# A change to a kernel

A Trainium2 kernel in raw Bass. Each change is traced through the code before it is run; then its result is given, and at the end why.

## The inputs

From the reference program:

~~~python
kernel_name = 'mk_adaln_d2_jaxref_r8_fe24c0'
~~~

The reference program's inputs, by name, type and shape:

~~~text
L0_attn_x: float32 [4, 1024, 128]
L0_attn_W_attn: float32 [128, 384]
L0_attn_b_attn: float32 [384]
L0_attn_W_proj: float32 [128, 128]
L0_attn_b_proj: float32 [128]
L0_ffn_gate_w: float32 [8, 128]
L0_ffn_experts_gate_up: float32 [8, 352, 128]
L0_ffn_experts_down: float32 [8, 128, 176]
L0_ffn_shared_gate_w: float32 [352, 128]
L0_ffn_shared_up_w: float32 [352, 128]
L0_ffn_shared_down_w: float32 [128, 352]
L0_ffn_shared_expert_gate_w: float32 [1, 128]
L0_c: float32 [4, 128]
L0_wmod: float32 [128, 768]
L1_attn_in_W: float32 [128, 128]
L1_attn_in_b: float32 [128]
L1_attn_log_dt: float32 [128]
L1_attn_C: float32 [128, 32, 2]
L1_attn_log_A_real: float32 [128, 32]
L1_attn_A_imag: float32 [128, 32]
L1_attn_D_skip: float32 [128]
L1_attn_glu_W: float32 [256, 128]
L1_attn_glu_b: float32 [256]
L1_attn_out_W: float32 [128, 128]
L1_attn_out_b: float32 [128]
L1_ffn_Wg: float32 [8, 128]
L1_ffn_W1: float32 [8, 352, 128]
L1_ffn_W2: float32 [8, 352, 128]
L1_ffn_W3: float32 [8, 128, 352]
L1_c: float32 [4, 128]
L1_wmod: float32 [128, 768]
~~~

## The kernel

This version passes the check below. Parts that the changes do not touch are left out, as marked.

~~~python
from contextlib import ExitStack
import numpy as np
import concourse.bass as bass
from concourse import mybir
F32 = mybir.dt.float32
BF16 = mybir.dt.bfloat16
U32 = mybir.dt.uint32
ALU = mybir.AluOpType
ACT = mybir.ActivationFunctionType
AX = mybir.AxisListType
P = 128
NB, T, C = 4, 1024, 128
TOK = NB * T
NT = TOK // P
TPB = T // P
ST = 512
NH, HD = 16, 8
HQ = 4
# ... lines 19 to 21 left out
KR = TERMS * HD
# ... lines 23 to 31 left out
def semaphore_of(nc, phase, name):
    s = phase.enter_context(nc.semaphore(name))
    phase.callback(nc.sync.sem_clear, s)
    return s
def after(eng, sem, n):
    if not (isinstance(n, int) and n <= 0):
        eng.wait_ge(sem, n)
# ... lines 39 to 47 left out
class Work:
    pass
class Chain:
    def __init__(self, eng, sem, base=0):
        self.eng, self.sem, self.base, self.n = eng, sem, base, 0
    def __call__(self, ins):
        self.n += 1
        ins.then_inc(self.sem, 1)
        self.eng.wait_ge(self.sem, self.base + self.n)
def batch_statistics(nc, link, w, b):
    v, st, s = nc.vector, w.bnst, slice(b * TPB, (b + 1) * TPB)
    for t in range(b * TPB, (b + 1) * TPB):
        ins = v.bn_stats(st[:, t, :], w.x[:, t, :])
    link(ins)
    v.tensor_tensor(w.mean[:, s], st[:, s, 1], st[:, s, 4], ALU.add)
    v.tensor_tensor(w.t0[:, s], st[:, s, 1], st[:, s, 4], ALU.subtract)
    link(v.tensor_tensor(w.t1[:, s], st[:, s, 2], st[:, s, 5], ALU.add))
    v.tensor_scalar(w.mean[:, s], w.mean[:, s], 0.5, None, ALU.mult)
    v.tensor_tensor(w.t0[:, s], w.t0[:, s], w.t0[:, s], ALU.mult)
    link(v.tensor_scalar(w.t1[:, s], w.t1[:, s], 1.0 / C, EPS, ALU.mult, ALU.add))
    return v.scalar_tensor_tensor(out=w.t1[:, s], in0=w.t0[:, s], scalar=0.25, in1=w.t1[:, s], op0=ALU.mult, op1=ALU.add)
def front_phase(nc, w, d, m):
    with ExitStack() as ctx:
        sb = lambda n, s, t=F32: ctx.enter_context(nc.sbuf_tensor(n, s, t))
        ps = lambda n, s, t=F32: ctx.enter_context(nc.psum_tensor(n, s, t))
        sem = lambda n: semaphore_of(nc, ctx, n)
        NS = 2 * NB
# ... lines 75 to 98 left out
        st_step, var_done, root_done, shifted = sem("st_step"), sem("var_done"), sem("root_done"), sem("shifted")
# ... lines 100 to 104 left out
        with nc.Block() as block:
            @block.sync
            def _(sp):
# ... lines 108 to 126 left out
                sp.dma_start(w.bv[:], d.b_attn[2 * C:].rearrange("(o c) -> o c", o=1).to_broadcast([P, C])).then_inc(bv_in, 16)
# ... lines 128 to 134 left out
                sp.dma_start(w.bo[:], d.b_proj.rearrange("(o c) -> o c", o=1).to_broadcast([P, C])).then_inc(cst_in, 16)
# ... lines 136 to 174 left out
            def _(dve):
# ... lines 176 to 178 left out
                def statistics(b):
                    dve.wait_ge(x_in[b], 16)
                    batch_statistics(nc, link, w, b).then_inc(var_done, 1)
                def shifts(b):
                    dve.wait_ge(root_done, b + 1)
                    t = tiles_of(b)
                    link(v.reciprocal(w.rstd[:, t], w.t1[:, t]))
                    v.scalar_tensor_tensor(out=shift[:, t], in0=w.mean[:, t], scalar=-1.0, in1=w.rstd[:, t], op0=ALU.mult,
                                           op1=ALU.mult).then_inc(shifted, 1)
# ... lines 188 to 268 left out
            def _(act):
                def root(b):
                    act.wait_ge(var_done, b + 1)
                    of_batch = w.t1[:, b * TPB:(b + 1) * TPB]
                    nc.scalar.activation(of_batch, of_batch, ACT.Sqrt).then_inc(root_done, 1)
# ... lines 274 to 392 left out
OPENING = [0, 3]
# ... lines 394 to 396 left out
PBUF = [0, 1, 2, 3, 0, 1, 2, 0, 1, 3]
# ... lines 398 to 405 left out
NTI = len(TITEMS)
LAST = [max(m for m, units in enumerate(TITEMS) if any(c == cc for cc, u in units)) for c in range(NCH)]
# ... lines 408 to 412 left out
NS = len(SITEMS)
# ... lines 414 to 417 left out
def _ring():
    before = [("s", 0, n) for n in range(NS)] + [("s", 1, 0), ("s", 1, 1), (MAXT, 0, 0), ("s", 1, 2)]
    out = {(t, m): [] for t in range(NQUAD + 1) for m in range(NTI)}
    for t in range(1, NQUAD):
        for n in range(3 if t == 1 else 0, NS):
            at = place_of(t, n)
            out[at // NTI, at % NTI].append(("s", t, n))
        at = place_of(t, NS - 1) + 3
# ... lines 426 to 437 left out
PAIR = 2 * T
# ... lines 439 to 445 left out
def load_quad(sp, w, d, t):
    b, quad, buf = t // NQ, t % NQ, w.qk[t % 4]
    row = 0
    for n, rows in enumerate((3, 2, 1)):
        for side, term, step in ((0, n, 0), (1, 0, C * T)):
            for s in range(2):
                at = b * (3 * C * T) + quad * (HD * HQ * T) + (side * NB * 3 + term) * (C * T) + s * PAIR
# ... lines 453 to 456 left out
def attention_phase(nc, w, d):
    with ExitStack() as ctx:
        sb = lambda n, s, t=F32: ctx.enter_context(nc.sbuf_tensor(n, s, t))
        ps = lambda n, s, t=F32: ctx.enter_context(nc.psum_tensor(n, s, t))
        sem = lambda n: semaphore_of(nc, ctx, n)
# ... lines 462 to 496 left out
        with nc.Block() as block:
            @block.gpsimd
            def _(pool):
# ... lines 500 to 511 left out
                def residual(b):
                    if b == 0:
                        pool.wait_ge(gate_in, 16)
                    nc.gpsimd.tensor_tensor(gated_bias[:, b], w.gate[:, 0, b], w.bo[:], ALU.mult).then_inc(bias_gated, 1)
# ... lines 516 to 533 left out
            def _(sp):
                def max_to_rows(t):
                    sp.wait_ge(s_free, MAX_AT[t])
                    for s in range(2):
                        for r in range(2):
                            at = 64 * s + KR + r
# ... lines 540 to 560 left out
            def _(pe):
# ... lines 562 to 636 left out
                def after_item(t, m):
                    for c in range(NCH):
                        at = NTI * t + m - LAST[c] - (4 if c in OPENING else 3)
# ... lines 640 to 652 left out
            def _(act):
# ... lines 654 to 656 left out
                for t in range(NQUAD):
                    for m, units in enumerate(TITEMS):
# ... lines 659 to 664 left out
                        at = PBUF[c] * HQ + u
# ... lines 666 to 715 left out
def project_phase(nc, w, d):
    with ExitStack() as ctx:
        sb = lambda n, s, t=F32: ctx.enter_context(nc.sbuf_tensor(n, s, t))
        ps = lambda n, s, t=F32: ctx.enter_context(nc.psum_tensor(n, s, t))
        sem = lambda n: semaphore_of(nc, ctx, n)
# ... lines 721 to 724 left out
        po = ps("po", [P, 2, ST])
        y_in, y_tr, y_T, o_ps, o_step, x_done = sem("y_in"), sem("y_tr"), sem("y_T"), sem("o_ps"), sem("o_step"), sem("x_done")
        with nc.Block() as block:
# ... lines 728 to 737 left out
            def _(pe):
# ... lines 739 to 745 left out
                def project(b, u):
# ... lines 747 to 751 left out
                    ins.then_inc(o_ps, 1)
                staged(pe, 2 * NB, (0, transpose), (1, project))
            @block.vector
            def _(dve):
# ... lines 756 to 760 left out
                def residual(b, u):
                    s = 2 * b + u
                    dve.wait_ge(o_ps, s + 1)
# ... lines 764 to 766 left out
                    xs = w.x[:, bass.ds(b * TPB + u * 4, 4), :]
                    nc.vector.tensor_tensor(xs, xs, o[u][:], ALU.add).then_inc(x_done, 1)
# ... lines 769 to 777 left out
EMPTY = NE * RTILES
XROWS = (EMPTY + NE) * P
# ... lines 780 to 782 left out
def weights_parts(nc, w, d, layer, ctx, banks_of, freed):
# ... lines 784 to 788 left out
    sem = lambda n: semaphore_of(nc, ctx, f"{n}_w{layer}")
# ... lines 790 to 797 left out
    def load(sp, e):
        if e == NE:
            u, srcs, dn_src = WB, (d.sg, d.su), d.sd
        else:
            u, srcs, dn_src = e % WB, [a[e] for a in ups], down[e]
            if e >= WB:
                sp.wait_ge(w_tr, place(e - WB) + 1)
        if layer == 0 and e < NE:
            sp.wait_ge(zeroed, 1)
            sp.dma_start(rows[u][:, 0:2], srcs[0].rearrange("(k r) c -> r k c", k=2)[0:P]).then_inc(w_in[u], 16)
            sp.dma_start(rows[u][0:48, 2], srcs[0][I + P:2 * I]).then_inc(w_in[u], 16)
            sp.dma_start(rows[u][64:112, 2], srcs[0][P:I]).then_inc(w_in[u], 16)
        else:
            for k, src in enumerate(srcs):
                sp.dma_start(rows[u][:, k], src.rearrange("(n p) c -> p n c", p=R)).then_inc(w_in[u], 16)
        sp.dma_start(dn[u][:, 0:dn_src.shape[1]], dn_src).then_inc(w_in[u], 16)
# ... lines 814 to 841 left out
        ins = nc.scalar.copy(dst[0:cs[0], 0:len(full), :], bank[0:cs[0], 0:len(full) * C].rearrange("p (m c) -> p m c", c=C))
# ... lines 843 to 845 left out
    def clear(pool):
# ... lines 847 to 851 left out
def route_parts(nc, w, d, layer, ctx, bank):
    NR = NE + 1 if layer == 0 else NE
# ... lines 854 to 867 left out
    sem = lambda n: semaphore_of(nc, ctx, f"{n}_{layer}")
# ... lines 869 to 892 left out
    r_in, r_tr, r_step = sem("r_in"), sem("r_tr"), sem("r_step")
    var_done, root_done, h_done, tr_done, hT_done, h_kept = (sem("var_done"), sem("root_done"), sem("h_done"),
# ... lines 895 to 941 left out
    def tail(sp, e):
        if e == 0:
            sp.wait_ge(tails_set, 1)
        at = sp.value_load(w.tail[0:1, e:e + 1], min_val=0, max_val=XROWS - P)
        sp.dma_start(d.xg[layer][bass.ds(at, P), :], w.empty[:, e]).then_inc(tails_out, 16)
    def gpsimd_part(pool):
        if layer == 0:
            clear_rows(pool)
        for k in range(2):
            nc.gpsimd.iota(w.h[k][:, :, C:C + 1].bitcast(U32), pattern=[[P, NT], [0, 1]], base=k * TOK,
                           channel_multiplier=1).then_inc(ids_set, 1)
        pool.wait_ge(ids_set, 2)
    def scatter(pool, n):
# ... lines 955 to 959 left out
        nc.gpsimd.indirect_dma_start(out=d.xg[layer], out_offset=bass.IndirectOffsetOnAxis(ap=w.slot[:, k, t:t + 1], axis=0),
                                     in_=w.h[k][:, t, :], in_offset=None).then_inc(scattered[b], 16)
    link = Chain(nc.vector, r_step)
    def tables(dve, wave):
# ... lines 964 to 967 left out
        got = count[:, wave]
        if last:
            link(v.tensor_tensor(off[:], got, first_row[:], ALU.add))
            v.tensor_copy(w.tail[:], off[:]).then_inc(tails_set, 1)
            dve.wait_ge(tails_set, 1)
        link(v.tensor_scalar(nt[:], got, 63.5 if last else -63.5, 1.0 / P, ALU.add, ALU.mult))
# ... lines 974 to 982 left out
        link(v.tensor_tensor_scan(out=off[:], data0=w.iota[:, 1:2].to_broadcast([P, NE]), data1=nt[:], initial=0.0,
# ... lines 984 to 986 left out
        link(v.tensor_tensor(ge[:, 0:n], iota.rearrange("p (i o) -> p i o", o=1).to_broadcast([P, n, NE]),
                             off[:].rearrange("p (o e) -> p o e", o=1).to_broadcast([P, n, NE]), ALU.is_ge))
        v.tensor_tensor(jump[:, 0:n], ge[:, 0:n], skip[:].rearrange("p (o e) -> p o e", o=1).to_broadcast([P, n, NE]), ALU.mult)
# ... lines 990 to 995 left out
        link(v.tensor_tensor(digits, digits, w.octal[:].rearrange("p (o j) -> p o j", o=1).to_broadcast([P, n // UN, UN]), ALU.mult))
# ... lines 997 to 1008 left out
    def vector_part(dve):
        v = nc.vector
        weight = lambda k, b: w.h[k][:, tiles_of(b), C + 1:C + 2].rearrange("p t o -> p (t o)")
        def statistics(b):
            batch_statistics(nc, link, w, b).then_inc(var_done, 1)
        def rows(b):
            dve.wait_ge(root_done, b + 1)
            link(v.reciprocal(w.rstd[:, tiles_of(b)], w.t1[:, tiles_of(b)]))
            for u in range(2):
# ... lines 1018 to 1023 left out
                link(v.tensor_tensor(h, h, w.modr[:, 2 * layer + 1, b:b + 1, :].to_broadcast([P, 4, C]), ALU.mult))
                v.tensor_tensor(h, h, w.modr[:, 2 * layer, b:b + 1, :].to_broadcast([P, 4, C]), ALU.add).then_inc(h_done, 1)
        def experts_of(b):
# ... lines 1027 to 1033 left out
            if layer == 0:
                v.tensor_tensor(ex[:, s, :], top[:, s, :], top[:, s, 0:1].to_broadcast([P, TPB, 8]), ALU.subtract).then_inc(sub_done, 1)
# ... lines 1036 to 1039 left out
            eb = w.iota[:, 0:NE].rearrange("p (e o) -> p e o", o=1).to_broadcast([P, NE, TPB])
            for k in range(2):
                of_k = idf[:, s, k:k + 1].rearrange("p t o -> p o t").to_broadcast([P, NE, TPB])
# ... lines 1043 to 1051 left out
        def places(b):
# ... lines 1053 to 1064 left out
            ins = v.tensor_tensor(row[:], rank_ps.rearrange("p (e t) -> p e t", e=NE),
                                  first_row[:].rearrange("p (e o) -> p e o", o=1).to_broadcast([P, NE, TPB]), ALU.add)
# ... lines 1067 to 1087 left out
        statistics(0)
# ... lines 1089 to 1091 left out
        statistics(1)
# ... lines 1093 to 1095 left out
        for b in range(NB):
# ... lines 1097 to 1102 left out
            if b + 1 < NB:
                if b + 2 < NB:
                    statistics(b + 2)
# ... lines 1106 to 1113 left out
    def scalar_part(act):
        def root(b):
            act.wait_ge(var_done, b + 1)
            nc.scalar.activation(w.t1[:, tiles_of(b)], w.t1[:, tiles_of(b)], ACT.Sqrt).then_inc(root_done, 1)
# ... lines 1118 to 1138 left out
        def shared_out(s):
            act.wait_ge(d_ps, M * (s + 1))
            for j in range(4):
                t = 4 * s + j
                ins = nc.scalar.activation(w.sh[:, t, :], pd[:, s % 2, j * C:(j + 1) * C], ACT.Copy, scale=w.shw[:, t:t + 1])
# ... lines 1144 to 1170 left out
    def tensor_part(pe):
# ... lines 1172 to 1178 left out
        def logits(s):
# ... lines 1180 to 1182 left out
            for j in range(4):
                at = (4 * u + j) * NR
                ins = nc.tensor.matmul(logits_ps[:, at:at + NR], hT[:, s % HB, j * C:(j + 1) * C], w.rt[:], start=True, stop=True)
# ... lines 1186 to 1243 left out
    made = Work()
    made.sync, made.gpsimd, made.vector, made.scalar, made.tensor = sync_part, gpsimd_part, vector_part, scalar_part, tensor_part
    made.scatter, made.tables, made.tail, made.tails_out = scatter, tables, tail, tails_out
    made.tables_set, made.ranked, made.w_read, made.w_copied, made.sh_out = tables_set, ranked, w_read, w_copied, sh_out
    return made
def experts_parts(nc, w, d, layer, ctx, bank, routed):
# ... lines 1250 to 1255 left out
    sem = lambda n: semaphore_of(nc, ctx, f"{n}_{layer}")
# ... lines 1257 to 1266 left out
    yo = [sb(f"yo{u}", [P, C]) for u in range(UN)]
    place = sb("place", [P, UN], U32)
    pT, pd = [bank[:, 0, 0:P], bank[:, 6, 0:P]], [bank[:, 1, 0:C], bank[:, 7, 0:C]]
# ... lines 1270 to 1276 stand in the diff
        words, reached = {}, []
        def expert(n):
            if n in first_of and n not in reached:
# ... lines 1280 to 1285 left out
    def sync_part(sp):
        rows = d.xg[layer].rearrange("(i p) c -> i p c", p=P)
        for n in range(NSLOT):
# ... lines 1289 to 1299 left out
            at = sp.value_load(w.tile_row[0:1, n:n + 1], min_val=0, max_val=EMPTY + NE - 1)
            sp.dma_start(xt[n % UN][:], rows[bass.ds(at, 1)][0]).then_inc(x_in[n % UN], 16)
            if layer == 1 and waves[0][1] <= n < waves[0][1] + NE:
                routed.tail(sp, n - waves[0][1])
    def clear(pool):
        for u in range(WST):
            ins = pool.memset(hid[u][:, 1, :], 0.0)
        ins.then_inc(hid_set, 1)
    def scatter(pool, n):
        u = n % UN
        pool.wait_ge(y_done, n + 1)
        nc.gpsimd.indirect_dma_start(out=d.yk, out_offset=bass.IndirectOffsetOnAxis(ap=place[:, u:u + 1], axis=0),
                                     in_=yo[u][:], in_offset=None).then_inc(y_out[u], 16)
    def scalar_part(act):
# ... lines 1314 to 1318 left out
        def lay_up(n):
            after(act, up_ps, n - WST + 1)
            e = expert(n)
            nc.scalar.copy(up_at[n % WST][:, M * P:M * P + 352], w.up[:, bass.ds(e, 1)][:, 0, 1, :]).then_inc(up_laid, 1)
# ... lines 1323 to 1345 left out
    def vector_part(dve):
        expert = expert_reader(dve)
        def lay_gate(n):
            after(dve, up_ps, n - WST + 1)
            e = expert(n)
            of_e = w.up[:, bass.ds(e, 1)][:, 0, 0, :]
            nc.vector.tensor_copy(up_at[n % WST][:, 0:of_e.shape[-1]], of_e).then_inc(gate_laid, 1)
# ... lines 1353 to 1364 left out
        def gated(b):
            of_batch = w.sh[:, b * TPB:(b + 1) * TPB, :]
            nc.vector.tensor_tensor(of_batch, of_batch, w.gate[:, 1, b:b + 1, :].to_broadcast([P, TPB, C]), ALU.mult).then_inc(sh_gated, 1)
# ... lines 1368 to 1374 stand in the diff
        else:
            for u in range(WST):
                for k in range(2):
                    ins = nc.vector.memset(up_at[u][:, k * M * P + 352:(k + 1) * M * P], 0.0)
            ins.then_inc(pads_set, 1)
# ... lines 1380 to 1391 left out
    def tensor_part(pe):
# ... lines 1393 to 1397 left out
        def up(n):
            pe.wait_ge(in_T, n + 1)
            pe.wait_ge(gate_laid, n + 1)
# ... lines 1401 to 1405 left out
            else:
                pe.wait_ge(up_laid, n + 1)
# ... lines 1408 to 1412 left out
        def down(n):
# ... lines 1414 to 1416 left out
            wt = w.down[:, bass.ds(e, 1)][:, 0]
# ... lines 1418 to 1425 left out
        else:
            pe.wait_ge(pads_set, 1)
        for n in range(-2, NSLOT + 1):
# ... lines 1429 to 1431 left out
                up(n + 1)
            if 0 <= n - 1 < NSLOT:
# ... lines 1434 to 1440 stand in the diff
    gat = [[w.h[k][:].rearrange("p t c -> p (t c)")[:, u * ST:(u + 1) * ST].rearrange("p (j c) -> p j c", j=4) for u in range(4)]
           for k in range(2)]
    got = [sem(f"got{u}") for u in range(4)]
    c_step, x_done, stored = sem("c_step"), sem("x_done"), sem("x_stored")
    def sync_part(sp):
        for s in range(2 * NB):
            u = s % 4
            after(sp, x_done, s - 3)
            for k in range(2):
                at = k * TOK + s * ST
                sp.dma_start(gat[k][u], d.yk[at:at + ST, :].rearrange("(j p) c -> p j c", p=P)).then_inc(got[u], 16)
    def vector_part(dve):
        v = nc.vector
        link = Chain(dve, c_step)
        for s in range(2 * NB):
            u, b = s % 4, s // 2
            dve.wait_ge(got[u], 16 * 2 * (s // 4 + 1))
            a0, a1 = gat[0][u], gat[1][u]
            link(v.tensor_tensor(a0, a0, a1, ALU.add))
            link(v.tensor_tensor(a0, a0, w.gate[:, 3, b:b + 1, :].to_broadcast([P, 4, C]), ALU.mult))
            v.tensor_tensor(w.x[:, 4 * s:4 * s + 4, :], w.x[:, 4 * s:4 * s + 4, :], a0, ALU.add).then_inc(x_done, 1)
    def scalar_part(act):
        xo = d.out.rearrange("b (n p) c -> p (b n) c", p=P)
        for s in range(2 * NB):
            act.wait_ge(x_done, s + 1)
            act.dma_start(xo[:, 4 * s:4 * s + 4, :], w.x[:, 4 * s:4 * s + 4, :]).then_inc(stored, 16)
        act.wait_ge(stored, 16 * 2 * NB)
# ... lines 1468 to 1473 stand in the diff
        routed = route_parts(nc, w, d, layer, ctx, bank)
        experts = experts_parts(nc, w, d, layer, ctx, bank, routed)
        if layer == 1:
            combined = combine_parts(nc, w, d, ctx)
        with nc.Block() as block:
            @block.sync
            def _(sp):
                routed.sync(sp)
# ... lines 1482 to 1488 stand in the diff
                if layer == 0:
                    experts.clear(pool)
                routed.gpsimd(pool)
                ahead = 2 * NT if layer == 0 else ROWS_AHEAD
                for n in range(ahead):
                    routed.scatter(pool, n)
                for n in range(NSLOT):
                    experts.scatter(pool, n)
                    if ahead + n < 2 * NT:
                        routed.scatter(pool, ahead + n)
            @block.vector
# ... lines 1500 to 1506 stand in the diff
                routed.scalar(act)
                experts.scalar(act)
# ... lines 1509 to 1511 left out
            def _(pe):
                routed.tensor(pe)
                experts.tensor(pe)
# ... lines 1515 to 1522 left out
def s4_phase(nc, w, d, m):
    m.u_all = w.v[:].rearrange("p a b c -> p (a b c)").rearrange("p (c t) -> p c t", t=NT)
    m.h_keep = w.sh
    s4_core(nc, w, d, m)
    s4_gate(nc, w, d, m)
def s4_parameter_parts(nc, w, d, m, ctx, pm, px, spare):
    glub, inb, outb, dskip, cols = m.glub, m.inb, m.outb, m.dskip, m.cols
    sb = lambda n, s, t=F32: ctx.enter_context(nc.sbuf_tensor(n, s, t))
    sem = lambda n: semaphore_of(nc, ctx, n)
# ... lines 1532 to 1541 left out
    gflat, rflat, aflat = (x[:].rearrange("p k b c -> p (k b c)") for x in (w.gate, w.modr, w.moda))
# ... lines 1543 to 1563 left out
    def loads(sp):
# ... lines 1565 to 1574 left out
        sp.dma_start(inb[:], d.in_b.rearrange("(o c) -> o c", o=1).to_broadcast([P, C])).then_inc(s_in, 16)
        sp.dma_start(outb[:], d.out_b.rearrange("(o c) -> o c", o=1).to_broadcast([P, C])).then_inc(s_in, 16)
# ... lines 1577 to 1590 left out
    def rates(pool):
# ... lines 1592 to 1596 left out
        nc.gpsimd.tensor_copy(drows.rearrange("g (c n) -> g c n", c=CG),
                              drow.rearrange("g (c o) -> g c o", o=1).to_broadcast([NG, CG, NSTATE])).then_inc(rates_set, 1)
    def gpsimd(pool):
        g = nc.gpsimd
        link = Chain(pool, p_step)
        by_l = w.iota[:, 0:LW].rearrange("p (o l) -> p o l", o=1).to_broadcast([P, GI, LW])
        pool.wait_ge(zeroed, 1)
        pool.wait_ge(c_step, 2)
        for n in range(NI):
# ... lines 1606 to 1609 left out
            link(g.tensor_tensor(ph, by_l, cols[:, PH_, gs].rearrange("p (g o) -> p g o", o=1).to_broadcast([P, GI, LW]), ALU.mult))
            link(g.tensor_scalar(mag[n], ph, ROUND, ROUND, ALU.add, ALU.subtract))
            g.tensor_tensor(ph, ph, mag[n], ALU.subtract).then_inc(phase_done, 1)
        for n in range(NI):
# ... lines 1614 to 1622 left out
            for a, k in enumerate((CR_, CI_)):
                ins = g.tensor_tensor(cdiag[n % 2][:, :, a, 0:CG], cols[:, k, gs].rearrange("p (g o) -> p g o", o=1).to_broadcast([P, GI, CG]),
                                      own[:, a, :].rearrange("p (o c) -> p o c", o=1).to_broadcast([P, GI, CG]), ALU.mult)
# ... lines 1626 to 1700 left out
    link = Chain(nc.vector, c_step)
# ... lines 1702 to 1710 left out
        link(v.scalar_tensor_tensor(out=cols[:, R_, :], in0=ea[:], scalar=-1.0, in1=edt[:], op0=ALU.mult, op1=ALU.mult))
        link(v.scalar_tensor_tensor(out=cols[:, PH_, :], in0=edt[:], scalar=1.0 / (2.0 * np.pi), in1=raw[:, 0, :], op0=ALU.mult, op1=ALU.mult))
# ... lines 1713 to 1719 left out
    def coefficients(dve):
        v = nc.vector
        dve.wait_ge(e_done, 5)
        v.tensor_tensor(zz[:, 0:2, :], zz[:, 0:2, :], ex[:, 0:1, :].to_broadcast([P, 2, NG]), ALU.mult)
# ... lines 1724 to 1744 left out
    made = Work()
    made.loads, made.coefficient_loads, made.rates, made.gpsimd = loads, coefficient_loads, rates, gpsimd
    made.stored_behind, made.powers_kept, made.kernel_kept = stored_behind, powers_kept, kernel_kept
    made.coefficient_columns, made.weights, made.tensor, made.scalar = coefficient_columns, weights, tensor, scalar
    made.exponentials, made.phases, made.coefficients = exponentials, phases, coefficients
    return made
def s4_core(nc, w, d, m):
    cols, inT, inb, u_all, h = m.cols, m.inT, m.inb, m.u_all, m.h_keep
    NI = NG // GI
    CI = GI * CG
    with ExitStack() as ctx:
        sb = lambda n, s, t=F32: ctx.enter_context(nc.sbuf_tensor(n, s, t))
        sem = lambda n: semaphore_of(nc, ctx, n)
# ... lines 1758 to 1760 left out
        h_c = sb("h_c", [P, NG, 2, NT])
        s_all, h_all = sb("s_all", [P, TPB, NG, 2, NB]), sb("h_all", [P, TPB, NG, 2, NB])
        q = sb("hq", [P, 2, NG, 2, NB])
        y_odd, shift = sb("y_odd", [P, ST]), sb("shift4", [P, NT])
        bank = ctx.enter_context(nc.psum_tensor("s4_banks", [P, 8, ST], F32))
        matrix = lambda x, at: x[:, at:at + CI * P].rearrange("p (c l) -> p c l", l=P)
        flat, vflat = arena[:].rearrange("p a x -> p (a x)"), vr[:].rearrange("p n a g l -> p (n a g l)")
# ... lines 1768 to 1782 stand in the diff
        y_st = [sem(f"y_st{u}") for u in range(2)]
        with nc.Block() as block:
            @block.sync
            def _(sp):
# ... lines 1787 to 1807 stand in the diff
                    matrix_in(n)
                for n in (6, 7):
                    sp.wait_ge(t_ps, n - 5)
                    matrix_in(n)
                for n in range(NI):
                    sp.wait_ge(y_out, n + 1)
                    dst = bass.AP(d.yt.tensor, n * (CI * TOK), [[P, P], [CG * TOK, GI], [1, P]])
                    sp.dma_start(dst, yl[n % 2]).then_inc(y_st[n % 2], 16)
                for u in range(2):
                    sp.wait_ge(y_st[u], 16 * (NI // 2))
            @block.vector
# ... lines 1819 to 1834 stand in the diff
                    link(v.reciprocal(w.rstd[:, t], w.t1[:, t]))
                    v.scalar_tensor_tensor(out=shift[:, t], in0=w.mean[:, t], scalar=-1.0, in1=w.rstd[:, t], op0=ALU.mult,
                                           op1=ALU.mult).then_inc(shifted, 1)
                def rows(b):
                    dve.wait_ge(norm_done, b + 1)
                    for s in (2 * b, 2 * b + 1):
                        hs = h[:, 4 * s:4 * s + 4, :]
                        link(v.tensor_tensor(hs, hs, w.moda[:, 1, b:b + 1, :].to_broadcast([P, 4, C]), ALU.mult))
                        v.tensor_tensor(hs, hs, w.moda[:, 0, b:b + 1, :].to_broadcast([P, 4, C]), ALU.add).then_inc(h_done, 1)
                def inputs_out(s):
                    dve.wait_ge(u_ps, s + 1)
                    dst = u_all.rearrange("p c t -> p t c")[:, 4 * s:4 * s + 4, :]
                    v.tensor_tensor(dst, bank[:, 2 + s % 2, :].rearrange("p (j c) -> p j c", j=4),
                                    inb[:].rearrange("p (o c) -> p o c", o=1).to_broadcast([P, 4, C]), ALU.add).then_inc(u_out, 1)
                def states_out(n):
                    dve.wait_ge(s_ps, n + 1)
# ... lines 1851 to 1866 stand in the diff
                    rows(b)
                    if 0 < b < NB - 1:
                        inputs_out(2 * b - 2)
                        inputs_out(2 * b - 1)
                inputs_out(2 * NB - 2)
# ... lines 1872 to 1877 stand in the diff
                for t in range(1, TPB):
                    hp = h_all[:, t - 1].rearrange("p g a b -> p g (a b)")
                    for k, a in enumerate((DR_, DI_)):
                        cb = cols[:, a, :].rearrange("p (g o) -> p g o", o=1).to_broadcast([P, NG, 2 * NB])
# ... lines 1882 to 1887 left out
                for k in range(4):
                    gs = slice(k * PIECE, (k + 1) * PIECE)
                    hr, hi = (h_all[:, :, gs, a, :].rearrange("p t g b -> p g b t") for a in range(2))
                    cb = lambda a: cols[:, a, gs].rearrange("p (g o u) -> p g o u", o=1, u=1).to_broadcast([P, PIECE, NB, TPB])
# ... lines 1892 to 1894 left out
                    v.tensor_tensor(by_tile(qc[:, 2, gs]), hr, cb(CI_), ALU.mult)
                    link(v.tensor_tensor(by_tile(qc[:, 3, gs]), hi, cb(CR_), ALU.mult))
# ... lines 1897 to 1909 stand in the diff
                    of_batch = w.t1[:, b * TPB:(b + 1) * TPB]
                    act.wait_ge(var_done, b + 1)
# ... lines 1912 to 1917 stand in the diff
                    ins.then_inc(norm_done, 1)
                def transposed(s):
# ... lines 1920 to 1944 left out
            def _(pe):
# ... lines 1946 to 1958 left out
                def turn(n):
                    pe.wait_ge(p_in[n // 2], 16)
# ... lines 1961 to 1965 left out
                def states(n):
                    after(pe, s_out, n - 3)
                    for g in range(GI):
                        for a in range(2):
                            at = (2 * g + a) * NT
                            for c in range(CG):
                                r = slice(c * NSTATE, (c + 1) * NSTATE)
                                ins = nc.tensor.matmul(bank[r, n % 4, at:at + NT], vr[:, n, a, g, r], u_all[:, (n * GI + g) * CG + c, :],
                                                       start=True, stop=True, skip_group_check=True, tile_position=(0, c * NSTATE))
                    ins.then_inc(s_ps, 1)
                def local_part(n):
                    pe.wait_ge(tz_in[n], 16)
                    for g in range(GI):
                        for c in range(CG):
                            ins = nc.tensor.matmul(bank[c * NT:(c + 1) * NT, (4 + n) % 8, g * P:(g + 1) * P], u_all[:, n * CI + g * CG + c, :],
                                                   tz[n][:, g * CG + c, :], start=g == 0, stop=False, skip_group_check=True,
                                                   tile_position=(0, c * NT))
# ... lines 1983 to 2012 left out
def s4_gate(nc, w, d, m):
    gluT, glub, outT = m.gluT, m.glub, m.outT
    with ExitStack() as ctx:
        sb = lambda n, s, t=F32: ctx.enter_context(nc.sbuf_tensor(n, s, t))
        ps = lambda n, s, t=F32: ctx.enter_context(nc.psum_tensor(n, s, t))
        sem = lambda n: semaphore_of(nc, ctx, n)
        yT = [sb(f"gyT{u}", [P, ST]) for u in range(2)]
        sig = [sb(f"gsig{u}", [P, ST]) for u in range(2)]
        y2 = [sb(f"gy2{u}", [P, ST]) for u in range(2)]
        o = [sb(f"go{u}", [P, 4, C]) for u in range(2)]
# ... lines 2023 to 2029 stand in the diff
                def load(b, u):
                    s = 2 * b + u
                    after(sp, z_ps, s - 1)
                    sp.dma_start(yT[u][:], d.yt[:, bass.ds(s * ST, ST)]).then_inc(y_in[u], 16)
                staged(sp, 2 * NB, (0, load))
            @block.tensor
            def _(pe):
                def gates(b, u):
                    s = 2 * b + u
                    pe.wait_ge(y_in[u], 16 * b + 16)
                    after(pe, y2_done, s - 1)
                    for k in range(2):
                        ins = nc.tensor.matmul(pz[:, 2 * u + k, :], gluT[:, k, :], yT[u][:], start=True, stop=True)
                    ins.then_inc(z_ps, 1)
# ... lines 2044 to 2050 stand in the diff
                staged(pe, 2 * NB, (0, gates), (1, project))
            @block.scalar
            def _(act):
                def sigmoid(b, u):
                    s = 2 * b + u
                    act.wait_ge(z_ps, s + 1)
                    after(act, y2_done, s - 1)
                    nc.scalar.activation(sig[u][:], pz[:, 2 * u + 1, :], ACT.Sigmoid, bias=glub[:, 1:2]).then_inc(sg_done, 1)
                staged(act, 2 * NB, (0, sigmoid))
            @block.vector
            def _(dve):
                v = nc.vector
                def gated(b, u):
                    s = 2 * b + u
                    dve.wait_ge(sg_done, s + 1)
                    after(dve, o_ps, s - 1)
                    v.scalar_tensor_tensor(out=y2[u][:], in0=pz[:, 2 * u, :], scalar=glub[:, 0:1], in1=sig[u][:],
                                           op0=ALU.add, op1=ALU.mult).then_inc(y2_done, 1)
                def residual(b, u):
# ... lines 2070 to 2077 stand in the diff
def program(nc, d):
    d.qk = nc.dram_tensor("qk", [2, NB, 3, C, T], BF16, kind="Internal").ap()
    d.xg = [nc.dram_tensor(f"xg{layer}", [XROWS, XW], F32, kind="Internal").ap() for layer in range(2)]
    d.yk = nc.dram_tensor("yk", [2 * TOK + 2 * NE * P, C], F32, kind="Internal").ap()
    d.modrows = nc.dram_tensor("modrows", [10, NB, C], F32, kind="Internal").ap()
    d.powers = nc.dram_tensor("powers", [P, 2, NG, LW], F32, kind="Internal").ap()
    d.yt = nc.dram_tensor("yt", [C, TOK], F32, kind="Internal").ap()
    d.kpad = nc.dram_tensor("kpad", [C, 2 * P], F32, kind="Internal").ap()
    w = Work()
    with ExitStack() as ctx:
        sb = lambda n, shape, t=F32: ctx.enter_context(nc.sbuf_tensor(n, shape, t))
        w.x = sb("x", [P, NT, C])
# ... lines 2090 to 2094 left out
        w.bnst = sb("bnst", [P, NT, 6])
        w.mean, w.rstd, w.t0, w.t1 = (sb(n, [P, NT]) for n in ("mean", "rstd", "t0", "t1"))
        w.mod = sb("mod", [P, 2, NB])
        w.gate, w.modr = sb("gate", [P, 4, NB, C]), sb("modr", [P, 4, NB, C])
# ... lines 2099 to 2104 left out
        w.sh = w.y[:].rearrange("p a b c -> p (a b c)").rearrange("p (t c) -> p t c", c=C)
        m = Work()
        m.ident = w.ident
        m.inT, m.gluT, m.outT = sb("inT", [P, C]), sb("gluT", [P, 2, C]), sb("outT", [P, C])
        m.glub, m.inb, m.outb = sb("glub", [P, 2]), sb("inb", [P, C]), sb("outb", [P, C])
        m.dskip = sb("dskip", [P, NG // GI])
        m.cols = sb("cols", [P, 6, NG])
        operands = ExitStack()
        w.qk = [operands.enter_context(nc.sbuf_tensor(f"qk{b}", [P, 2, 2, T], BF16)) for b in range(4)]
        w.qk_in = [semaphore_of(nc, operands, f"qk_in{b}") for b in range(4)]
        w.ones_in = semaphore_of(nc, operands, "ones_in")
        w.term = [[operands.enter_context(nc.sbuf_tensor(f"term{u}_{n}", [P, 2, ST], BF16)) for n in range(3)] for u in range(2)]
        w.stored = [semaphore_of(nc, operands, f"stored{u}") for u in range(2)]
        with ExitStack() as first:
            sf = lambda n, shape, t=F32: first.enter_context(nc.sbuf_tensor(n, shape, t))
# ... lines 2120 to 2122 left out
            w.empty_out = semaphore_of(nc, first, "empty_out")
            front_phase(nc, w, d, m)
        attention_phase(nc, w, d)
        operands.close()
        project_phase(nc, w, d)
        w.slot = sb("slot", [P, 2, NT], U32)
# ... lines 2129 to 2137 stand in the diff
                w.down = so("down", [P, NE, (2, 3)[layer], C])
                w.h = [so(f"h{k}_", [P, NT, XW]) for k in range(2)]
                w.rt = so("rt", [P, (NE + 1, NE)[layer]])
# ... lines 2141 to 2152 left out
def _constants():
    bf16 = mybir.dt.np(BF16)
    at = np.arange(P)
    pos = np.arange(T, dtype=np.float32)
    timescale = np.float32(1250) ** (2.0 * np.arange(HD // 2, dtype=np.float32) / HD)
    angle = (pos[None, :] / timescale[:, None]).astype(np.float32)[at // HQ % (HD // 2)]
    return {
# ... lines 2160 to 2163 left out
        "maskb": np.where(at[None, :] > at[:, None], NEG, 0).astype(bf16),
        "trib": (at[:, None] < at[None, :]).astype(bf16),
# ... lines 2166 to 2186 left out
~~~

## The check

Each version is built for the chip and then run in the instruction-level simulator with its race detector on. The run must end, and the outputs must be finite and agree with the reference within bounds. A version can fail by a data race, a semaphore race, a deadlock, NaN or inf, wrong values, a read of memory that it has not written, or a refusal by the build. The simulator fills memory that was never written with NaN and refuses most reads of bytes that still belong to an earlier tile.

## Change 1, to the kernel above

~~~diff
--- before.py
+++ after.py
@@ -1270,7 +1270,8 @@
     pg, pu = [bank[:, 2], bank[:, 4]], [bank[:, 3], bank[:, 5]]
     x_in = [sem(f"xin{u}") for u in range(UN)]
     y_out = w.y_out[layer]
-    pads_set, hid_set, gate_laid, up_laid, sh_gated = sem("pads_set"), sem("hid_set"), sem("gate_laid"), sem("up_laid"), sem("sh_gated")
+    pads_set, hid_set, gate_laid, up_laid = sem("pads_set"), sem("hid_set"), sem("gate_laid"), sem("up_laid")
+    sh_gated, sh_added = sem("sh_gated"), sem("sh_added")
     in_ps, in_T, up_ps, s_done, hid_done, dn_ps, y_done = (
         sem("ein_ps"), sem("ein_T"), sem("eup_ps"), sem("es_done"), sem("ehid_done"), sem("edn_ps"), sem("ey_done"))
     def expert_reader(eng):
@@ -1368,7 +1369,7 @@
         def added(b):
             dve.wait_ge(sh_gated, b + 1)
             of_batch = slice(b * TPB, (b + 1) * TPB)
-            nc.vector.tensor_tensor(w.x[:, of_batch, :], w.x[:, of_batch, :], w.sh[:, of_batch, :], ALU.add)
+            nc.vector.tensor_tensor(w.x[:, of_batch, :], w.x[:, of_batch, :], w.sh[:, of_batch, :], ALU.add).then_inc(sh_added, 1)
         if layer == 0:
             dve.wait_ge(routed.sh_out, 2 * NB)
             dve.wait_ge(hid_set, 1)
@@ -1434,7 +1435,7 @@
                 down(n - 1)
     made = Work()
     made.sync, made.scatter, made.vector, made.scalar, made.tensor = sync_part, scatter, vector_part, scalar_part, tensor_part
-    made.clear = clear
+    made.clear, made.sh_added = clear, sh_added
     return made
 def combine_parts(nc, w, d, ctx):
     sem = lambda n: semaphore_of(nc, ctx, n)
@@ -1468,6 +1469,32 @@
     made = Work()
     made.sync, made.vector, made.scalar = sync_part, vector_part, scalar_part
     return made
+def first_sum(nc, w, d, ctx):
+    sem = lambda n: semaphore_of(nc, ctx, n)
+    flat = [a[:].rearrange("p a b c -> p (a b c)") for a in (w.v, w.y)]
+    gat = [[flat[s // 4][:, (2 * (s % 4) + k) * ST:(2 * (s % 4) + k + 1) * ST].rearrange("p (j c) -> p j c", j=4) for k in range(2)]
+           for s in range(2 * NB)]
+    got = [sem(f"got4{s}") for s in range(2 * NB)]
+    s_step, x_done, var_done = sem("sum_step"), sem("x_done4"), sem("c_var")
+    link = Chain(nc.vector, s_step)
+    def load(sp, s):
+        for k in range(2):
+            at = k * TOK + s * ST
+            sp.dma_start(gat[s][k], d.yk[at:at + ST, :].rearrange("(j p) c -> p j c", p=P)).then_inc(got[s], 16)
+    def combine(dve, s):
+        v = nc.vector
+        dve.wait_ge(got[s], 16 * 2)
+        a0, a1 = gat[s]
+        link(v.tensor_tensor(a0, a0, a1, ALU.add))
+        link(v.tensor_tensor(a0, a0, w.gate[:, 1, s // 2:s // 2 + 1, :].to_broadcast([P, 4, C]), ALU.mult))
+        xs = w.x[:, 4 * s:4 * s + 4, :]
+        v.tensor_tensor(xs, xs, a0, ALU.add).then_inc(x_done, 1)
+    def statistics(dve, b):
+        dve.wait_ge(x_done, 2 * b + 2)
+        batch_statistics(nc, link, w, b).then_inc(var_done, 1)
+    made = Work()
+    made.load, made.combine, made.statistics, made.x_done, made.var_done = load, combine, statistics, x_done, var_done
+    return made
 def layer_phase(nc, w, d, layer):
     with ExitStack() as ctx:
         bank = ctx.enter_context(nc.psum_tensor(f"banks_{layer}", [P, 8, ST], F32))
@@ -1482,7 +1509,11 @@
                 experts.sync(sp)
                 for u in range(UN):
                     sp.wait_ge(w.y_out[layer][u], 16 * (NSLOT // UN))
-                if layer == 1:
+                if layer == 0:
+                    sp.wait_ge(experts.sh_added, NB)
+                    for s in range(2 * NB):
+                        w.first.load(sp, s)
+                else:
                     combined.sync(sp)
             @block.gpsimd
             def _(pool):
@@ -1500,7 +1531,11 @@
             def _(dve):
                 routed.vector(dve)
                 experts.vector(dve)
-                if layer == 1:
+                if layer == 0:
+                    w.first.combine(dve, 0)
+                    w.first.combine(dve, 1)
+                    w.first.statistics(dve, 0)
+                else:
                     combined.vector(dve)
             @block.scalar
             def _(act):
@@ -1768,15 +1803,14 @@
         low = [matrix(flat, u * CI * P) for u in range(4)]
         tz = low + [matrix(vflat, (2 + u) * CI * P) for u in range(2)] + low[0:2]
         qc = vflat[:, 0:4 * NG * NT].rearrange("p (k g t) -> p k g t", k=4, g=NG)
-        gat = [[flat[:, (2 * s + k) * ST:(2 * s + k + 1) * ST].rearrange("p (j c) -> p j c", j=4) for k in range(2)] for s in range(2 * NB)]
         hflat = h_all[:].rearrange("p t g a b -> p (t g a b)")
         hT = [hflat[:, u * ST:(u + 1) * ST] for u in range(2)]
         yl = [x.rearrange("p (g l) -> p g l", g=GI) for x in (q[:].rearrange("p k g a b -> p (k g a b)"), y_odd[:])]
-        i_step, r_step, o_step = sem("i_step"), sem("r_step4"), sem("o_step4")
+        i_step, r_step = sem("i_step"), sem("r_step4")
         h_done, tr_done, hT_done, u_ps, u_out = (sem("sh_done"), sem("str_done"), sem("shT_done"), sem("u_ps"), sem("u_out"))
         s_ps, s_out, hc_done = sem("s_ps4"), sem("s_out4"), sem("hc_done")
-        p_in, got = [sem(f"p_in{k}") for k in range(4)], [sem(f"got4{s}") for s in range(2 * NB)]
-        x_done, var_done, root_done = sem("x_done4"), sem("c_var"), sem("c_root")
+        p_in, root_done = [sem(f"p_in{k}") for k in range(4)], sem("c_root")
+        x_done, var_done, combine, statistics = w.first.x_done, w.first.var_done, w.first.combine, w.first.statistics
         shifted, norm_done, turn_ps, turn_out = sem("shifted4"), sem("norm4"), sem("turn_ps"), sem("turn_out")
         tz_in = [sem(f"tz_in{n}") for n in range(NI)]
         t_ps, y_ps, y_out = sem("t_ps"), sem("y_ps"), sem("y_out4")
@@ -1787,21 +1821,12 @@
                 def matrix_in(n):
                     src = bass.AP(d.kpad.tensor, n * (CI * 2 * P) + 1, [[1, P], [2 * P, CI], [1, P]])
                     sp.dma_start(tz[n], src).then_inc(tz_in[n], 16)
-                def outputs_in(s):
-                    for k in range(2):
-                        at = k * TOK + s * ST
-                        sp.dma_start(gat[s][k], d.yk[at:at + ST, :].rearrange("(j p) c -> p j c", p=P)).then_inc(got[s], 16)
                 def powers_in(k):
                     gs = slice(2 * k * GI, 2 * (k + 1) * GI)
                     sp.dma_start(powr[:, :, gs, :], d.powers[:, :, gs, :]).then_inc(p_in[k], 16)
                 for k in range(4):
-                    outputs_in(2 * k)
-                    outputs_in(2 * k + 1)
-                    if k > 0:
-                        powers_in(k - 1)
-                powers_in(3)
+                    powers_in(k)
                 for n in range(4):
-                    sp.wait_ge(x_done, 2 * n + 2)
                     matrix_in(n)
                 sp.wait_ge(s_ps, NI)
                 for n in (4, 5):
@@ -1819,16 +1844,6 @@
             def _(dve):
                 v = nc.vector
                 link = Chain(dve, i_step)
-                def combine(s):
-                    dve.wait_ge(got[s], 16 * 2)
-                    a0, a1 = gat[s]
-                    link(v.tensor_tensor(a0, a0, a1, ALU.add))
-                    link(v.tensor_tensor(a0, a0, w.gate[:, 1, s // 2:s // 2 + 1, :].to_broadcast([P, 4, C]), ALU.mult))
-                    xs = w.x[:, 4 * s:4 * s + 4, :]
-                    v.tensor_tensor(xs, xs, a0, ALU.add).then_inc(x_done, 1)
-                def statistics(b):
-                    dve.wait_ge(x_done, 2 * b + 2)
-                    batch_statistics(nc, link, w, b).then_inc(var_done, 1)
                 def shifts(b):
                     dve.wait_ge(root_done, b + 1)
                     t = slice(b * TPB, (b + 1) * TPB)
@@ -1851,16 +1866,15 @@
                     src = bank[:, n % 4, 0:2 * GI * NT].rearrange("p (x t) -> p x t", t=TPB)
                     dst = s_all[:, :, n * GI:(n + 1) * GI].rearrange("p t g a b -> p (g a b) t")
                     v.tensor_copy(dst, src).then_inc(s_out, 1)
-                combine(0)
-                combine(1)
-                statistics(0)
+                AHEAD, BEHIND = ([2], [5], [6], []), ([3, 4], [], [7], [])
                 for b in range(NB):
+                    for s in AHEAD[b]:
+                        combine(dve, s)
+                    shifts(b)
+                    for s in BEHIND[b]:
+                        combine(dve, s)
                     if b + 1 < NB:
-                        combine(2 * b + 2)
-                    shifts(b)
-                    if b + 1 < NB:
-                        combine(2 * b + 3)
-                        statistics(b + 1)
+                        statistics(dve, b + 1)
                     if b + 1 == NB:
                         inputs_out(2 * b - 2)
                         inputs_out(2 * b - 1)
@@ -1872,6 +1886,9 @@
                 inputs_out(2 * NB - 1)
                 for n in range(NI):
                     states_out(n)
+                    if n % 2 == 1:
+                        hb = h[:, n // 2 * TPB:(n // 2 + 1) * TPB, :]
+                        v.tensor_tensor(hb, hb, m.outb[:].rearrange("p (o c) -> p o c", o=1).to_broadcast([P, TPB, C]), ALU.add)
                 dve.wait_ge(s_out, NI)
                 link = Chain(dve, r_step)
                 link(v.memset(h_all[:, 0], 0.0))
@@ -1897,13 +1914,6 @@
                     v.tensor_tensor(h_c[:, gs, 0, :], qc[:, 0, gs], qc[:, 1, gs], ALU.subtract)
                     v.scalar_tensor_tensor(out=h_c[:, gs, 1, :], in0=qc[:, 2, gs], scalar=-1.0, in1=qc[:, 3, gs], op0=ALU.mult,
                                            op1=ALU.subtract).then_inc(hc_done, 1)
-                link = Chain(dve, o_step)
-                link(v.tensor_tensor(h[:], h[:], m.outb[:].rearrange("p (o c) -> p o c", o=1).to_broadcast([P, NT, C]), ALU.add))
-                for b in range(NB):
-                    hb = h[:, b * TPB:(b + 1) * TPB, :]
-                    ins = v.tensor_tensor(hb, hb, w.gate[:, 2, b:b + 1, :].to_broadcast([P, TPB, C]), ALU.mult)
-                link(ins)
-                v.tensor_tensor(w.x[:], w.x[:], h[:], ALU.add)
             @block.scalar
             def _(act):
                 def root(b):
@@ -1912,6 +1922,7 @@
                     nc.scalar.activation(of_batch, of_batch, ACT.Sqrt).then_inc(root_done, 1)
                 def norm(b):
                     act.wait_ge(shifted, b + 1)
+                    act.wait_ge(x_done, b + 5)
                     for t in range(b * TPB, (b + 1) * TPB):
                         ins = nc.scalar.activation(h[:, t, :], w.x[:, t, :], ACT.Identity, bias=shift[:, t:t + 1],
                                                    scale=w.rstd[:, t:t + 1])
@@ -2023,7 +2034,8 @@
         pz = ps("gpz", [P, 4, ST])
         po = ps("gpo", [P, 2, ST])
         y_in = [sem(f"gy_in{u}") for u in range(2)]
-        z_ps, sg_done, y2_done, o_ps, o_step, x_done = (sem("g" + n) for n in ("z_ps", "sg_done", "y2_done", "o_ps", "o_step", "x_done"))
+        z_ps, sg_done, y2_done, o_ps, o_read, o_step, x_done = (
+            sem("g" + n) for n in ("z_ps", "sg_done", "y2_done", "o_ps", "o_read", "o_step", "x_done"))
         with nc.Block() as block:
             @block.sync
             def _(sp):
@@ -2044,7 +2056,7 @@
                 def project(b, u):
                     s = 2 * b + u
                     pe.wait_ge(y2_done, s + 1)
-                    after(pe, o_step, s)
+                    after(pe, o_read, s - 1)
                     for j in range(4):
                         ins = nc.tensor.matmul(po[:, u, j * C:(j + 1) * C], y2[u][:, j * C:(j + 1) * C], outT[:], start=True, stop=True)
                     ins.then_inc(o_ps, 1)
@@ -2070,8 +2082,10 @@
                     s = 2 * b + u
                     dve.wait_ge(o_ps, s + 1)
                     link = Chain(dve, o_step, s)
-                    link(v.tensor_tensor(o[u][:], po[:, u, :].rearrange("p (j c) -> p j c", j=4),
-                                         w.gate[:, 2, bass.ds(b, 1), :].to_broadcast([P, 4, C]), ALU.mult))
+                    hs = m.h_keep[:, b * TPB + u * 4:b * TPB + u * 4 + 4, :]
+                    v.tensor_tensor(o[u][:], po[:, u, :].rearrange("p (j c) -> p j c", j=4), hs, ALU.add).then_inc(o_read, 1)
+                    dve.wait_ge(o_read, s + 1)
+                    link(v.tensor_tensor(o[u][:], o[u][:], w.gate[:, 2, bass.ds(b, 1), :].to_broadcast([P, 4, C]), ALU.mult))
                     xs = w.x[:, bass.ds(b * TPB + u * 4, 4), :]
                     v.tensor_tensor(xs, xs, o[u][:], ALU.add).then_inc(x_done, 1)
                 staged(dve, 2 * NB, (0, gated), (1, residual))
@@ -2129,9 +2143,12 @@
         w.shw = sb("shw", [P, NT])
         w.tile_expert = sb("tile_expert", [P, NSLOT // UN], mybir.dt.int32)
         w.tile_row, w.tail = sb("tile_row", [P, NSLOT], mybir.dt.int32), sb("tail", [P, NE], mybir.dt.int32)
+        sums = ExitStack()
+        w.first = first_sum(nc, w, d, sums)
         for layer in range(2):
             if layer == 1:
                 s4_phase(nc, w, d, m)
+                sums.close()
             with ExitStack() as own:
                 so = lambda n, shape: own.enter_context(nc.sbuf_tensor(f"{n}{layer}", shape, F32))
                 w.up = so("up", [P, NE, layer + 1, (GU, 352)[layer]])
~~~

### Trace

1. The diff, hunk by hunk.
 - experts_parts: new semaphore `sh_added`, incremented by `added(b)` and exported.
 - `first_sum`: moves the layer-0 combine. Buffers `gat` lie in `w.v` (s = 0..3) and `w.y` (s = 4..7). Semaphores are `got4{s}`, `sum_step`, `x_done4`, `c_var`.
 - layer_phase: in layer 0, sync waits and issues 16 loads; vector runs combine 0 and 1 and statistics 0.
 - s4_core names: `gat` in `arena` goes, and `o_step4` goes.
 - s4_core sync: output loads and the `x_done` waits before `matrix_in(0..3)` go.
 - s4_core vector: new order AHEAD/BEHIND; `outb` is added to `h` inside the `states_out` loop; the final gate and x sum go.
 - s4_core scalar: `norm` also waits `x_done >= b + 5`.
 - s4_gate: `o_read` is new, and residual computes (po + h) * gate.
 - program: the `sums` stack is opened before the layers and closed after s4_phase.

2. Sizes of the new `gat`. `w.sh` is `w.y` seen as `(t c)` with c=128 and NT=32, so 4096 floats per partition. `u_all` views `w.v` as `(c t)` with t=32; with c=128 that is also 4096. The largest index is (2*3+1+1)*512 = 4096, so both fit exactly. gat[4+b] covers floats 1024b to 1024b+1023 of `w.y`, exactly tiles 8b..8b+7 of `h`.

3. Loads in layer 0: may they overwrite a live `w.sh`? `added` reads `w.sh` and then increments `sh_added`; sync waits `sh_added, NB` = 4 before the first load. `gated` and `shared_out` come earlier through `sh_gated` and `routed.sh_out`. For `d.yk`, sync has already waited `w.y_out[layer][u]` for 16*(NSLOT//UN) on every u, the full count, which the Trainium skill's DMA page names as the only sign that the data has landed. If left-out lines place other layer-0 scratch in `w.v`, the last scatter still follows `y_done` of every slot; those lines are unseen. No cycle arises: `added` and the experts' vector work precede `combine(dve, 0)` and need none of the loads.

4. `w.x` between `added` and combine 0. The final add of `added` has no vector wait of its own, but combine 0 waits `got[0]` for 32, and those loads were issued after `sh_added >= 4`. The order passes through sync. Within combine, both multiply/add steps on a0 are linked on `sum_step`; the chain object and its semaphore both survive the block, so counts continue 2, 4, 6 and so on.

5. `statistics(0)` waits `x_done >= 2`, after combines 0 and 1, covering tiles 0..7. It writes `mean`, `t0`, `t1`, which the routing used long before. `var_done` becomes 1 and remains until s4_core's `root(0)` waits for 1. Loads 2..7 may be in flight when the block ends; their targets are persistent buffers and their semaphores live in `sums`, cleared only after s4_phase.

6. s4_core vector by hand.
 - b=0: combine 2, shifts(0), combines 3 and 4 (x_done 5), statistics(1) needs 4. rows(0) needs norm(0), which needs x_done 5: present.
 - b=1: combine 5 (6), shifts(1), statistics(2) needs 6. norm(1) needs 6. Then inputs_out(0) and (1).
 - b=2: combine 6, shifts(2), combine 7 (8), statistics(3) needs 8. norm(2) needs 7.
 - b=3: shifts(3), no combine or statistics; norm(3) needs 8.
 The scalar order of root and norm is left out, but either root(b+1) before norm(b) or after it finds its counts: combine 4+b always precedes rows(b) and needs nothing from norm(b). No cycle.

7. Does norm(b) overwrite an unread gat[4+b]? It writes `h` tiles 8b..8b+7 and waits `x_done >= b+5`; combines run in order 0..7, so count b+5 means combine 4+b has completed its read of a0. The landing of the DMA was awaited by that combine. Closed.

8. Does inputs_out overwrite gat[0..3]? inputs_out(0) writes scattered columns over all of `w.v`. It first runs in b=1, after statistics(1) waited x_done >= 4 and statistics(2) waited 6. Combines 0..3 are complete. Closed.

9. `matrix_in(0..3)` without waits. tz[0..3] are flat floats 0..8191 of `arena`; before, `gat` filled that same 16*512 = 8192 range, and the removed waits guarded it. Now `gat` is elsewhere. Could `powr` lie there? The old `outputs_in` and `powers_in` writes were unordered against each other, and outputs filled all 8192 floats, so overlap would already have been a race. `powr` is defined in left-out lines. `tz[6]` and `tz[7]` still wait t_ps. `d.kpad` was written in an earlier phase, and its completion wait lies in left-out code.

10. `outb` added to `h` at n = 1, 3, 5, 7: batches n//2 = 0..3. Could the PE still be reading `h` for transposes? inputs_out(7) has waited u_ps 8; those products use the transposes, and the page on TensorE says MATMULs complete in program order. The last `rows` write precedes the same chain by `h_done`. PE `states` reads `u_all`, not `h`. The result meets its reader in s4_gate, behind the block's end. Closed.

11. Arithmetic. Before: x + gate*(h+outb), then + gate*po. Now residual forms (po + h_with_outb)*gate + x. These agree to rounding. One PSUM input and one SBUF input are legal for VectorE, and the output o[u] is SBUF.

12. s4_gate semaphores. `o_read` reaches s+1 per residual. project(s) waits o_read >= s-1, so residuals 0..s-2 have read; residual s-2 is the last reader of po[:, u]. s=2 needs 1, s=7 needs 6. po's two halves are 2 KiB each after the four-bank `pz`, so the PE write and VectorE read concern different banks. `Chain(dve, o_step, s)` links once per residual and waits s+1, matching. The explicit wait on `o_read` covers the read of o[u] by the multiply.

13. `m.h_keep[:, b * TPB + u * 4:b * TPB + u * 4 + 4, :]` uses a plain slice, while neighbouring lines use `bass.ds`. Is b a runtime value? `staged` is left out. `u` indexes Python lists, and `after` admits non-int counts, so a runtime b cannot be excluded; with a Python b the slice covers tiles 0..31 correctly. The printed lines show no fault.

14. Lifetime. `sums.close()` runs with no later context open above it and clears counts after the s4 blocks; layer 1 uses none of them. No SBUF is added. Semaphores grow by about a dozen in layer 0, whose total cannot be formed.

15. Weighing. Every moved buffer has a wait that closes it. The riskiest new access is norm's write into `w.y` over combine operands, closed by `act.wait_ge(x_done, b + 5)`. The remaining doubt is the plain slice under the unseen `staged` and the unseen aliases. The forecast is a pass.

Verdict before the run: it passes the check (chance of passing: 77 in 100).

### Result

The version passed the check.

## Why change 1 passed

A near version deadlocked:

~~~text
DeadlockException: Deadlock detected!
simulate(): machine quiescent with 63 timeline(s) still parked — deadlock:
  core 0 I-15770: parked on SemWait { wait: SyncWait { sync_type: semaphore, id: 154, ant_name: Some("s_ps4"), wait_mode: sem_ge_imm, wait_value: Some(8), wait_reg: None }, receive_overhead_ns: 0 }
  core 0 I-15832: parked on SemWait { wait: SyncWait { sync_type: semaphore, id: 145, ant_name: Some("norm4"), wait_mode: sem_ge_imm, wait_value: Some(1), wait_reg: None }, receive_overhead_ns: 7 }
[cut]
~~~

From that version to this one:

~~~diff
--- before.py
+++ after.py
@@ -1867,10 +1867,12 @@
                     dst = s_all[:, :, n * GI:(n + 1) * GI].rearrange("p t g a b -> p (g a b) t")
                     v.tensor_copy(dst, src).then_inc(s_out, 1)
+                AHEAD, BEHIND = ([2], [5], [6], []), ([3, 4], [], [7], [])
                 for b in range(NB):
+                    for s in AHEAD[b]:
+                        combine(dve, s)
+                    shifts(b)
+                    for s in BEHIND[b]:
+                        combine(dve, s)
                     if b + 1 < NB:
-                        combine(dve, 2 * b + 2)
-                    shifts(b)
-                    if b + 1 < NB:
-                        combine(dve, 2 * b + 3)
                         statistics(dve, b + 1)
                     if b + 1 == NB:
~~~

The tightest point is `act.wait_ge(x_done, b + 5)` in `norm`. It stops `norm(b)` from writing `h` tiles 8b to 8b+7, which share bytes of `w.y` with `gat[4+b]`, before `combine` 4+b has read them. That wait holds only if the vector queue issues combine 4+b before `rows(b)`, which itself waits `norm_done`.

`AHEAD, BEHIND = ([2], [5], [6], []), ([3, 4], [], [7], [])` arranges that. Before `rows(0)` to `rows(3)`, `x_done` can reach 5, 6, 8 and 8, against needs of 5, 6, 7 and 8. `statistics(1)` to `statistics(3)` need 4, 6 and 8 and find 5, 6 and 8.

The near version issued `combine(dve, 2 * b + 2)` and `combine(dve, 2 * b + 3)`, so only combines 0 to 3 preceded `rows(0)`. `x_done` stopped at 4, `norm(0)` waited for 5, and combine 4 stood behind `rows(0)` on the in-order vector queue. The message fits: I-15832 is parked on `norm4` for 1, the wait of `rows(0)`. I-15770 on `s_ps4` for 8 is likely sync's `sp.wait_ge(s_ps, NI)`, a consequence. The rule comes from the code's counts and the in-order queue.

On a chip. No chip run of this version is shown, and a pass in the simulator leaves that open.

The trace in hindsight. Step 6 decided it, with step 7: they count combine 4+b before `rows(b)` and its operand read before `norm(b)` writes. These are the very counts on which the near version deadlocked.

Step 4 is false in "counts continue 2, 4, 6 and so on". The chain is shared with `batch_statistics`, which links three times, so `sum_step` stands at 2, 4, then 7 after statistics 0 and 9 after combine 2. Each wait still follows the chain's own count, so nothing breaks.

Steps 3, 9, 13 and 14 rested partly on left-out lines. The pass settles, for the simulator, their doubts about `w.v` scratch, `powr` and `d.kpad`, the plain slice under `staged`, and the semaphore total.

To carry over. When a buffer moves onto one that a later stage overwrites and that stage gains a count wait, recount, for each trip of the in-order queue that produces the count, whether the needed increment is issued before that queue waits on the stage.
